# A change to a kernel

A Trainium2 kernel in Tile for eight cores. Each change is traced through the code before it is run; then its result is given, and at the end why.

## The inputs

From the reference program:

~~~python
kernel_name = 'mk_conv_preact_d2_conv_nchw96_cb91d3'
~~~

The reference program's inputs, by name, type and shape, before any split over the cores:

~~~text
x: bfloat16 [8, 96, 256, 256]
L0_conv_w_qkv: bfloat16 [288, 96]
L0_conv_w_proj: bfloat16 [96, 96]
L0_conv_gamma: bfloat16 [96]
L0_conv_beta: bfloat16 [96]
L1_conv_base_w: bfloat16 [96, 1, 5, 5]
L1_conv_base_b: bfloat16 [96]
L1_conv_base_scale: bfloat16 [1, 96, 1, 1]
L1_conv_wconv_w: bfloat16 [3, 384, 1, 5, 5]
L1_conv_wscale: bfloat16 [3, 1, 384, 1, 1]
~~~

## The kernel

This version passes the check below. Parts that the changes do not touch are left out, as marked.

~~~python
from contextlib import ExitStack
import numpy as np
import ml_dtypes
from concourse import mybir
import concourse.bass as bass
import concourse.tile as tile
BF = mybir.dt.bfloat16
F32 = mybir.dt.float32
A = mybir.AluOpType
AF = mybir.ActivationFunctionType
# ... lines 11 to 27 stand in the diff
    eye = np.eye(128)
    perm = np.zeros((96, 96))
    for h in range(8):
        for m in range(12):
            perm[h * 12 + m, m * 8 + h] = 1.0
    mask = np.zeros((96, 104))
    for c in range(96):
        for j in range(96):
            mask[c, j] = 1.0 if c // 12 == j % 8 else 0.0
        mask[c, 96 + c // 12] = 1.0
    hm = np.zeros((96, 8))
    for j in range(96):
        hm[j, j % 8] = 1.0
    cb = np.zeros((128, 128 + 96 + 104 + 8))
    cb[:, 0:128] = eye
    cb[:96, 128:224] = perm
    cb[:96, 224:328] = mask
    cb[:96, 328:336] = hm
    gm = np.zeros((96, 192), np.float32)
    for c in range(96):
        for d in range(96):
            gm[c, d] = 1.0 if c // 3 == d // 3 else 0.0
        gm[c, 96 + c] = 1.0
    return _bf(cb), gm
def dr(nc, a, name):
    return nc.inline_tensor(a, name=name)
def phase_a(tc, ins, xr, yr, st128, E, cst, wargs):
    from concourse.kernels.custom_comms.mesh import tile_mesh_allgather_device, tile_mesh_alltoall_device
    nc = tc.nc
    cb, gm = cst
    st_sb = st128[0:96, :]
    I128 = cb[:, 0:128]
    I96 = cb[0:96, 0:96]
    perm = cb[0:96, 128:224]
    mask = cb[0:96, 224:328]
# ... lines 63 to 71 stand in the diff
        with tc.sbuf_pool(name="wt", bufs=1) as wp:
            wq = wp.tile([96, 3, 96], BF, name="wq")
            nc.sync.dma_start(out=wq[:], in_=ins["L0_conv_w_qkv"][:, :].rearrange("(t o) c -> o t c", t=3))
            wpj = wp.tile([96, 96], BF, name="wpj")
            nc.sync.dma_start(out=wpj[:], in_=ins["L0_conv_w_proj"][:, :])
            WT32 = wp.tile([96, 288], F32, name="WT32")
            WpT = wp.tile([96, 96], BF, name="WpT")
            Wqk = wp.tile([97, 192], BF, name="Wqk")
            Wv = wp.tile([97, 96], BF, name="Wv")
            WqN = wp.tile([96, 97], BF, name="WqN")
            g32 = wp.tile([96, 193], F32, name="g32")
            with tc.psum_pool(name="p1w", bufs=1) as pw, tc.psum_pool(name="p1", bufs=4) as pp, \
                    tc.psum_pool(name="p1g", bufs=1) as pg, tc.sbuf_pool(name="s1", bufs=2) as s1, \
                    tc.psum_pool(name="p1b", bufs=2) as pb, tc.sbuf_pool(name="s1w", bufs=1) as s1w:
                pwt = pw.tile([96, 384], F32, name="pwt")
                for t in range(3):
                    nc.tensor.matmul(pwt[:, t * 96:t * 96 + 96], wq[:, t, :], perm if t < 2 else I96, start=True, stop=True)
                nc.tensor.matmul(pwt[:, 288:384], wpj[:], I96, start=True, stop=True)
                nc.vector.tensor_copy(WT32[:], pwt[:, 0:288])
                nc.vector.tensor_copy(WpT[:], pwt[:, 288:384])
                gram = pg.tile([128, 97], F32, name="gram")
                xins, xbt = {}, {}
                def load(wy):
                    if wy < 16:
                        xins[wy] = s1.tile([96, 4096], BF, name="xin")
                        nc.sync.dma_start(out=xins[wy][:], in_=x[0, :, 16 * wy:16 * wy + 16, :].rearrange("c r w -> c (r w)"))
                def reblock(wy):
                    if wy < 16:
                        xbt[wy] = s1.tile([96, 4096], BF, name="xb1")
                        nc.vector.tensor_copy(
                            xbt[wy][:].rearrange("c (X r w) -> c X r w", X=16, r=16),
                            xins.pop(wy)[:].rearrange("c (r X w) -> c X r w", X=16, r=16))
                        nc.scalar.dma_start(out=xs[:, wy, :], in_=xbt[wy][:])
                def transp(wy, i0):
                    for f in range(2):
                        pt = pp.tile([128, 4, 128], F32, name="pt")
                        for i in range(4):
                            n = i0 + 4 * f + i
                            nc.tensor.matmul(pt[:, i, 0:96], xbt[wy][:, n * 128:(n + 1) * 128], I96, start=True, stop=True)
                        dst = XT[i0 // 8][:, 0:96, :].rearrange("p c (i j) -> p i c j", j=16)[:, 4 * f:4 * f + 4, :, wy]
                        if (i0 // 4 + f) % 8 in (0, 1, 3, 4, 6):
                            nc.scalar.activation(dst, pt[:, :, 0:96], AF.Copy)
                        else:
                            nc.vector.tensor_copy(dst, pt[:, :, 0:96])
                def grams(wy, i0):
                    q = i0 // 8
                    for i in range(8):
                        idx = i * 16 + wy
                        nc.tensor.matmul(gram[:], XT[q][:, 0:128, idx], XT[q][:, 0:97, idx],
# ... lines 121 to 127 stand in the diff
                    for i0 in range(0, 32, 8):
                        transp(wy, i0)
# ... lines 130 to 135 stand in the diff
                        for k in range(8):
                            wb.step(wy // 8, 8 * (wy % 4) + k)
                while pend:
                    grams(*pend.pop(0))
                nc.vector.tensor_copy(g32[:, 0:97], gram[0:96, :])
                tmp = wp.tile([96, 96], F32, name="tmpd")
                nc.vector.tensor_tensor(tmp[:], g32[:, 0:96], gm[:, 96:192], A.mult)
                nc.vector.tensor_reduce(st_sb[:, 4:5], tmp[:], AX.X, A.add)
                nc.vector.tensor_copy(st_sb[:, 3:4], g32[:, 96:97])
                pgs = pw.tile([96, 2], F32, name="pwt")
                nc.tensor.matmul(pgs[:], gm[:, 0:96], st_sb[:, 3:5], start=True, stop=True)
                mv = wp.tile([96, 4], F32, name="mv")
                nc.vector.tensor_scalar(mv[:, 0:2], pgs[:], 1.0 / (3 * NPIX), None, A.mult)
                rstd, u = group_stats(nc, wp, mv[:, 0:1], mv[:, 1:2], "a")
                L = wp.tile([96, 97], F32, name="Lm")
                nc.vector.tensor_scalar(L[:, 0:96], gm[:, 96:192], rstd, None, A.mult)
                nc.vector.tensor_copy(L[:, 96:97], u)
                pa = pw.tile([97, 288], F32, name="pwt")
                nc.tensor.matmul(pa[:], L[:], WT32[:], start=True, stop=True)
                nc.vector.tensor_copy(Wqk[:], pa[:, 0:192])
                nc.vector.tensor_copy(Wv[:], pa[:, 192:288])
                pn = pw.tile([96, 97], F32, name="pwt")
                nc.tensor.matmul(pn[:], WT32[:, 0:96], L[:], start=True, stop=True)
                nc.vector.tensor_copy(WqN[:], pn[:])
            with tc.psum_pool(name="p2k", bufs=2) as pk, tc.psum_pool(name="p2g", bufs=1) as pg, \
                    tc.psum_pool(name="p2w", bufs=5) as pw, tc.sbuf_pool(name="s2", bufs=2) as s2, \
                    tc.sbuf_pool(name="s2b", bufs=1) as s2b, tc.sbuf_pool(name="s2q", bufs=5) as s4, \
# ... lines 163 to 173 stand in the diff
                NB = 2
                Ks = [s2b.tile([128, 8, 104], BF, name=f"Kb{i}") for i in range(NB)]
                for t in Ks:
                    nc.gpsimd.memset(t[:, :, 96:104], 1.0)
                gy = pg.tile([128, 193], F32, name="gy")
                G = {}
                groups = [(X, k) for X in range(16) for k in range(4)]
                NG = len(groups)
                def blk(gi, b):
                    return xbs[gi % NX][:, b * 128:(b + 1) * 128]
                def ldx(gi):
                    if gi < NG:
                        X, k = groups[gi]
                        nc.sync.dma_start(out=xbs[gi % NX][0:96, :].rearrange("c (w f) -> c w f", w=4),
                                          in_=xs[:, 4 * k:4 * k + 4, X * 256:X * 256 + 256])
                def sE(gi, h):
# ... lines 190 to 192 left out
                    for hf in range(2 * h, 2 * h + 2):
                        pq = pk.tile([128, 2, 192], F32, name="pq")
                        for b in range(2):
                            nc.tensor.matmul(pq[:, b, :], blk(gi, hf * 2 + b), Wqk[:], start=True, stop=True)
                        nc.scalar.activation(qk[:, 2 * hf:2 * hf + 2, :], pq[:], AF.Copy)
                def sSQ(gi):
# ... lines 199 to 201 left out
                    nc.vector.tensor_tensor(SQ[:], qf, qf, A.mult)
                def sTree(gi):
                    d = G[gi]
                    SQ = d["SQ"]
                    nc.gpsimd.tensor_tensor(SQ[:, :, 0:48], SQ[:, :, 0:48], SQ[:, :, 48:96], A.add)
                    nc.gpsimd.tensor_tensor(SQ[:, :, 0:24], SQ[:, :, 0:24], SQ[:, :, 24:48], A.add)
                    N2 = d["N2"] = s2.tile([128, 16, 8], F32, name="N2")
                    nc.gpsimd.tensor_tensor(N2[:], SQ[:, :, 0:8], SQ[:, :, 8:16], A.add)
                    nc.gpsimd.tensor_tensor(N2[:], N2[:], SQ[:, :, 16:24], A.add)
# ... lines 211 to 214 left out
                def sRK(gi):
# ... lines 216 to 218 left out
                    nc.scalar.activation(rk[:], LN[:, :, 1, :], AF.Exp, scale=-0.5)
                    nq = d["nq"] = s4.tile([128, 8, 8], F32, name="nq")
                    nc.scalar.activation(nq[:], LN[:, :, 0, :], AF.Exp, scale=0.5)
                def sK(gi):
# ... lines 223 to 225 left out
                    nc.vector.tensor_tensor(
                        K[:, :, 0:96].rearrange("p b (m h) -> p b m h", h=8),
                        d["qk"][:, :, 96:192].rearrange("p b (m h) -> p b m h", h=8),
                        rk[:].unsqueeze(2).broadcast_to([128, 8, 12, 8]), A.mult)
                def sB(gi):
# ... lines 231 to 233 left out
                    pG = pw.tile([128, 4, 104], F32, name="w")
                    for w in range(4):
                        for g in range(2):
                            idx = (2 * (X % 4) + g) * 16 + 4 * k + w
                            nc.tensor.matmul(pG[:, w, :], XT[X // 4][:, 0:128, idx], K[:, 2 * w + g, :], start=(g == 0), stop=(g == 1))
                    Gs = d["Gs"] = s2.tile([97, 416], BF, name="Gs")
                    nc.scalar.activation(Gs[:], pG[0:97].rearrange("p w f -> p (w f)"), AF.Copy)
                def sD1(gi):
                    d = G[gi]
                    pS = pw.tile([96, 4], F32, name="w")
                    pKV = pw.tile([96, 4, 104], F32, name="w")
# ... lines 245 to 248 left out
                    nc.vector.tensor_tensor(KVT[:], pKV[:], mask.unsqueeze(1).broadcast_to([96, 4, 104]), A.mult)
                    KS = d["KS"] = s2.tile([96, 4, 8], BF, name="KS")
                    nc.vector.scalar_tensor_tensor(KS[:], pS[:].unsqueeze(2).broadcast_to([96, 4, 8]), 1e-6,
                                                   hm.unsqueeze(1).broadcast_to([96, 4, 8]), A.add, A.mult)
                def sD2(gi):
                    d = G[gi]
                    pM = pw.tile([104, 4, 96], F32, name="w")
                    for w in range(4):
                        nc.tensor.matmul(pM[:, w, :], d["KVT"][:, w, :], WpT[:], start=True, stop=True)
                    pW = pw.tile([97, 32], F32, name="w")
# ... lines 259 to 263 left out
                def sF1(gi):
                    d = G[gi]
                    pD = pw.tile([128, 8, 8], F32, name="w")
# ... lines 267 to 269 left out
                    nc.vector.scalar_tensor_tensor(Dn[:], d["nq"][:], 256.0, pD[:], A.mult, A.add)
                def sF2(gi):
# ... lines 272 to 275 left out
                    nc.scalar.activation(rD[:], Dn[:], AF.Exp, scale=-1.0)
                def sQ(gi):
# ... lines 278 to 280 left out
                    nc.vector.tensor_tensor(
                        QS[:, :, 0:96].rearrange("p b (m h) -> p b m h", h=8),
                        d["qk"][:, :, 0:96].rearrange("p b (m h) -> p b m h", h=8),
                        rD[:].unsqueeze(2).broadcast_to([128, 8, 12, 8]), A.mult)
                def sQ2(gi):
                    d = G[gi]
                    nc.gpsimd.tensor_tensor(d["QS"][:, :, 96:104], d["nq"][:], d["rD"][:], A.mult)
                def sA(gi):
                    d = G[gi]
                    QTS = d["QTS"] = s2.tile([104, 8, 128], BF, name="QTS")
                    pT = pw.tile([104, 8, 128], BF, name="w")
# ... lines 292 to 294 left out
                def sC(gi):
                    d = G[gi]
                    X, k = groups[gi]
                    ydst = YT[X // 4][:, 0:96, :].rearrange("p c (g j) -> p j g c", j=16)
                    for hf in range(2):
                        pY = pw.tile([128, 4, 96], F32, name="w")
# ... lines 301 to 303 left out
                        nc.scalar.activation(ydst[:, j0:j0 + 2, g0:g0 + 2, :], pY[:].rearrange("p (w g) c -> p w g c", g=2), AF.Copy)
                def sZ(gi):
                    del G[gi]
                    X, k = groups[gi]
                    yt = YT[X // 4]
                    last4 = X % 4 == 3 and k == 3
                    for b in range(8):
                        w, g = b // 2, b % 2
                        idx = (2 * (X % 4) + g) * 16 + 4 * k + w
                        first = gi == 0 and b == 0
                        last = gi == NG - 1 and b == 7
                        nc.tensor.matmul(gy[:, 0:96], yt[:, :, idx], yt[:, 0:96, idx], start=first, stop=False)
                        nc.tensor.matmul(gy[:, 96:193], yt[:, :, idx], XT[X // 4][:, 0:97, idx], start=False, stop=last)
# ... lines 317 to 323 stand in the diff
                        f(gi)
                ldx(0), ldx(1)
                for t in range(NG + 6):
                    ldx(t + 2)
                    with tc.manual_schedule(engines={mybir.EngineType.PE, mybir.EngineType.Activation, mybir.EngineType.DVE}):
                        go(sSQ, t - 1)
                        go(lambda g: sE(g, 0), t)
                        go(sB, t - 3)
                        go(sA, t - 5)
                        go(sLN, t - 2)
                        go(lambda g: sE(g, 1), t)
                        go(sRK, t - 2)
                        go(sF1, t - 4)
                        go(sD1, t - 3)
                        go(sF2, t - 4)
                        go(sK, t - 2)
                        go(sQ, t - 4)
                        go(sZ, t - 6)
                        go(sC, t - 5)
                        go(sD2, t - 3)
                        go(sTree, t - 1)
# ... lines 345 to 351 stand in the diff
                nc.vector.tensor_reduce(st_sb[:, 1:2], tmp[:], AX.X, A.add)
# ... lines 353 to 360 stand in the diff
    o = pool.tile([96, 2, n], F32, name="gs_o" + nm)
    nc.vector.tensor_tensor(v[:, 0, :], mean, mean, A.mult)
    nc.vector.tensor_tensor(v[:, 1, :], msq, v[:, 0, :], A.subtract)
    nc.vector.tensor_scalar(v[:, 1, :], v[:, 1, :], 0.0, 1e-5, A.max, A.add)
    nc.scalar.activation(v[:, 1, :], v[:, 1, :], AF.Ln)
    nc.scalar.activation(o[:, 0, :], v[:, 1, :], AF.Exp, scale=-0.5)
    nc.vector.scalar_tensor_tensor(o[:, 1, :], mean, -1.0, o[:, 0, :], A.mult, A.mult)
    return o[:, 0, :], o[:, 1, :]
def const_b():
    T = np.zeros((125, 46 + 512), np.float32)
    Ar, Bc = T[:, :46].reshape(125, 2, 23), T[:, 46:].reshape(125, 16, 2, 16)
    for py in range(2):
        for ri in range(23):
# ... lines 374 to 381 left out
    for mx in range(16):
        for tx in range(2):
            for kx in range(16):
                sx, px = kx + 16 * tx - mx, mx % 2
                dx, sg = (sx + px) // 2, (-1) ** (px + (sx + px) % 2)
                for dy in range(5):
                    if 0 <= dx < 5:
                        for s in range(4):
                            Bc[s * 25 + dy * 5 + dx, mx, tx, kx] = sg if s % 2 else 1
                    if 0 <= sx - 2 < 5:
                        Bc[100 + dy * 5 + sx - 2, mx, tx, kx] = 1.0
# ... lines 393 to 400 left out
                        U[ys[a] * 16 + xs[b], a * 3 + b, oy * 16 + ox] = 0.5
    P = np.zeros((128, 4, 128), np.float32)
    R = np.zeros((128, 2, 2, 64), np.float32)
    for ky in range(8):
        for kx in range(16):
            k = ky * 16 + kx
            for dy in range(2):
                for dx in range(2):
                    P[k, dy * 2 + dx, (4 * dy + ky // 2) * 16 + 8 * dx + kx // 2] = 0.5
            if kx >= 4:
                R[k, ky // 4, 0, (ky % 4) * 16 + kx - 4] = 1.0
            else:
                R[k, ky // 4, 1, (ky % 4) * 16 + kx + 12] = 1.0
# ... lines 414 to 439 stand in the diff
        F = self.F = self.p.tile([125, 16, 2, 368], BF, name="F")
        A_ = self.T[:, 0:46].unsqueeze(1).unsqueeze(3).broadcast_to([125, 8, 46, 16])
        B_ = self.T[:, 46:558].rearrange("p (m t k) -> p m t k", m=16, t=2)
# ... lines 443 to 458 stand in the diff
        else:
            nc.vector.tensor_copy(dst, src)
        if k == 31:
            nc.scalar.dma_start(out=self.WD[:, tx], in_=self.WT[:])
def stats(tc, ins, E, gm, parx, pid, bcast):
    nc = tc.nc
    with tc.sbuf_pool(name="stp", bufs=1, reuse_waits="tile") as p, tc.psum_pool(name="stq", bufs=1, reuse_waits="tile") as pq:
        gb = p.tile([96, 2], BF, name="gb")
        nc.sync.dma_start(out=gb[:, 0:1], in_=ins["L0_conv_gamma"][:].unsqueeze(1))
        nc.sync.dma_start(out=gb[:, 1:2], in_=ins["L0_conv_beta"][:].unsqueeze(1))
        e = p.tile([96, 5, 8], F32, name="e")
        nc.vector.tensor_scalar(e[:], E[0:96, :, 0:5].rearrange("p b f -> p f b"), 1.0 / NPIX, None, A.mult)
        t = p.tile([96, 2], F32, name="tt")
        nc.vector.tensor_reduce(t[:], e[:, 0:2, :], AX.X, A.add)
        nc.vector.tensor_scalar(t[:], t[:], 0.125, None, A.mult)
        rs, u = group_stats(nc, p, t[:, 0:1], t[:, 1:2], "b")
        par = p.tile([96, 18], F32, name="par")
        a, bb = par[:, 0:1], par[:, 1:2]
        nc.vector.tensor_tensor(a, rs, gb[:, 0:1], A.mult)
        nc.vector.scalar_tensor_tensor(bb, u, gb[:, 0:1], gb[:, 1:2], A.mult, A.add)
        s12 = p.tile([96, 2, 8], F32, name="s12")
        w = p.tile([96, 2, 8], F32, name="w")
        sy, syy, syx, sx, sxx = (e[:, i, :] for i in range(5))
        nc.vector.scalar_tensor_tensor(w[:, 0, :], sy, a, sx, A.mult, A.add)
        nc.vector.tensor_scalar(s12[:, 0, :], w[:, 0, :], bb, None, A.add)
        nc.vector.scalar_tensor_tensor(w[:, 0, :], w[:, 0, :], 2.0, bb.broadcast_to([96, 8]), A.mult, A.add)
        nc.vector.scalar_tensor_tensor(w[:, 0, :], w[:, 0, :], bb, sxx, A.mult, A.add)
        nc.vector.tensor_scalar(w[:, 1, :], syy, a, None, A.mult)
        nc.vector.scalar_tensor_tensor(w[:, 1, :], syx, 2.0, w[:, 1, :], A.mult, A.add)
        nc.vector.scalar_tensor_tensor(s12[:, 1, :], w[:, 1, :], a, w[:, 0, :], A.mult, A.add)
        pg = pq.tile([96, 16], F32, name="pg2")
        nc.tensor.matmul(pg[:], gm[:, 0:96], s12[:].rearrange("p a b -> p (a b)"), start=True, stop=True)
        mv = p.tile([96, 16], F32, name="mv2")
        nc.vector.tensor_scalar(mv[:], pg[:], 1.0 / 3, None, A.mult)
# ... lines 493 to 501 stand in the diff
    R = lambda h, tx: cb[:, 1664 + (2 * h + tx) * 64:1664 + (2 * h + tx) * 64 + 64]
    O, L, H = 0, 1, 2
    with tc.sbuf_pool(name="bs", bufs=1, reuse_waits="tile") as sb, tc.sbuf_pool(name="bw", bufs=2, reuse_waits="tile") as sw, \
            tc.sbuf_pool(name="bo", bufs=3, reuse_waits="tile") as so, tc.sbuf_pool(name="bx", bufs=2, reuse_waits="tile") as sx, \
            ExitStack() as ctx:
        T1 = sb.tile([128, 10, 8, 18], BF, name="T1")
        T2 = sb.tile([128, 6, 8, 10], BF, name="T2")
# ... lines 509 to 533 stand in the diff
            for q in range(4):
                nc.vector.tensor_tensor(x2v[:, :, 8 * q:8 * q + 8, :], t[:, :, q, :].rearrange("p b (i j) -> p b i j", j=16),
                                        xt[:, :, q, cc, :].rearrange("p b (i j) -> p b i j", j=16), A.add)
# ... lines 537 to 545 stand in the diff
            Zv = ch[c]["Zv"]
            nc.vector.tensor_copy(E1[:, :, :, 1:16], Zv[:, :, 1].rearrange("p X (b j) -> p X b j", b=8)[:, :, :, 0:15])
            nc.vector.tensor_copy(S0[:, :, :, 0:15], Zv[:, :, 0].rearrange("p X (b j) -> p X b j", b=8)[:, :, :, 1:16])
        def low(c):
            d = ch[c]
            Zv = d["Zv"]
            W = lambda lev, ty, tx: Ws[c][:, tx, lev, ty, :]
            for h in range(2):
                p1 = pq.tile([128, 4, 8, 16], F32, name="sm")
                for k in range(4):
                    dy, dx = k // 2, k % 2
                    rhs = Zv.rearrange("p (A x) g f -> p A x g f", x=2)[:, 4 * h:4 * h + 4, dx, dy, :]
                    nc.tensor.matmul(p1[:].rearrange("p a b j -> p a (b j)"), P(dy, dx), rhs, start=(k == 0), stop=(k == 3))
                nc.scalar.activation(T1[:, 1 + 4 * h:5 + 4 * h, :, 1:17], p1[:], AF.Copy)
            yield
            p2 = pq.tile([128, 4, 8, 8], F32, name="sm")
            for k in range(4):
                dy, dx = k // 2, k % 2
                rhs = T1[:, 1:9, :, 1:17].rearrange("p (A x) b (j y) -> p A x b j y", x=2, y=2)[:, :, dx, :, :, dy]
                nc.tensor.matmul(p2[:], P(dy, dx), rhs, start=(k == 0), stop=(k == 3))
            nc.scalar.activation(T2[:, 1:5, :, 1:9], p2[:], AF.Copy)
            C1 = d["C1"] = sb.tile([128, 2, 9, 128], BF, name="C1")
            C2 = sb.tile([128, 5, 8, 9], BF, name="C2")
            pcs = []
            for a0 in range(0, 9, 3):
                pc = pq.tile([128, 3, 8, 17], F32, name="sm")
                pcs.append(pc)
                for k in range(4):
                    ty, tx = k // 2, k % 2
                    nc.tensor.matmul(pc[:], W(1, ty, tx), T1[:, a0 + tx:a0 + tx + 3, :, ty:ty + 17], start=(k == 0), stop=False)
                if a0 == 3:
                    p3 = pq.tile([128, 5, 8, 9], F32, name="sm")
                    for k in range(4):
                        ty, tx = k // 2, k % 2
                        nc.tensor.matmul(p3[:], W(2, ty, tx), T2[:, tx:tx + 5, :, ty:ty + 9], start=(k == 0), stop=(k == 3))
# ... lines 581 to 596 left out
        def outp(c, g, h, ob):
            d = ch[c]
            Zv, xg = d["Zv"], d["xg"]
            W = lambda ty, tx: Ws[c][:, tx, 0, ty, :]
            flat = lambda t: t.rearrange("p b j -> p (b j)")
            ps = pp.tile([128, 8, 8, 16], F32, name="ps")
            for part in range(2):
                for s in range(8):
                    X = 8 * h + s
                    todo = []
                    def add(lhsT, rhs, lo, hi, y0, y1):
                        todo.append((lhsT, rhs.rearrange("k (y x) -> k y x", x=16)[:, :, lo:hi], ps[:, s, y0:y1, lo:hi]))
                    if part == 0:
                        for tx in range(2):
                            Xt = X + tx
                            lo, hi = 8 * tx, 16
                            rlo, rhi = (0, 12) if tx == 0 else (12, 16)
                            if X == 15:
                                lo, hi, Xt = (0, 12, 15) if tx == 0 else (12, 16, 0)
                            z0, z1 = Zv[:, Xt, 0, :], Zv[:, Xt, 1, :]
                            if g == 0:
                                add(z0, W(0, tx), lo, hi, 0, 8)
                                add(z1, W(1, tx), lo, hi, 0, 8)
                                add(xg[:, Xt, 0, :], R(1, tx), rlo, rhi, 0, 4)
                                add(xg[:, Xt, 1, :], R(0, tx), rlo, rhi, 4, 8)
                            else:
                                add(z0, W(1, tx)[:, 64:128], lo, hi, 0, 4)
                                add(flat(E1[:, Xt]), W(0, tx)[:, 64:128], lo, hi, 0, 4)
                                add(z1, W(0, tx)[:, 0:64], lo, hi, 4, 8)
                                add(flat(S0[:, Xt]), W(1, tx)[:, 0:64], lo, hi, 4, 8)
                                add(xg[:, Xt, 0, :], R(0, tx), rlo, rhi, 0, 4)
                                add(xg[:, Xt, 1, :], R(1, tx), rlo, rhi, 4, 8)
                    else:
# ... lines 630 to 633 left out
                            xs_ = [(O, (X + 1) // 2, 0, 16)]
                        else:
                            xs_ = [(L, X // 2, 0, 4), (H, X // 2 + 1, 4, 16)]
                        for xc, X1, lo, hi in xs_:
                            if g == 0:
                                add(C1[:, 0, X1, :], U(L, xc)[:, 0:64], lo, hi, 0, 4)
                                add(C1[:, 1, X1, :], U(H, xc)[:, 64:128], lo, hi, 4, 8)
                            else:
                                add(C1[:, 0, X1, :], U(O, xc)[:, 64:128], lo, hi, 0, 4)
                                add(C1[:, 1, X1, :], U(O, xc)[:, 0:64], lo, hi, 4, 8)
                    for n, (l, r, o) in enumerate(todo):
                        nc.tensor.matmul(o, l, r, start=(part == 0 and n == 0 and s % 4 == 0), stop=(part == 1 and n == len(todo) - 1 and s % 4 == 3))
                if part == 0:
# ... lines 647 to 672 stand in the diff
                loadw(c + 1)
                next(lw)
                next(oa)
                next(lw)
                next(ob_)
# ... lines 678 to 694 stand in the diff
def pick_engines(src, dst, rank, n):
    from concourse.libnrt import get_dma_mask_from_physical
    m = get_dma_mask_from_physical(src, dst)
    e = [i for i in range(16) if m >> i & 1]
    k = (rank * n) % len(e)
    return sum(1 << i for i in (e + e)[k:k + n])
def send_root(tc, ld, src, stream, NE=4):
    from concourse.libnrt import PhysicalAddress, logical_to_physical_core_id
    with tc.collective(replica_groups=ALL8, shared_outs=[ld[:]], sems=1, stream=stream, alternate_barrier_sems=True) as cc:
        for arm in tc.SwitchCoreId([mybir.EngineType.Pool], n=256):
            rank = arm.logical % 8
            root = logical_to_physical_core_id(arm.logical - rank, arm.node_id_4, trn_type="TRN2")
            if rank:
                cc.remote_dma(ld[:, rank - 1, :], src, remote_sem=cc.sems[0], pid=PhysicalAddress.from_phys(root).pnc,
                              routing_id=arm.pa.rid, dma_engine_mask=pick_engines(arm.pa.phys, root, rank, NE))
            else:
                cc.wait_entry_barrier(synchronizes=[ld[:]])
                cc.wait_inc(cc.sems[0], 7 * NE, acquire=[ld[:]])
def kernel(tc, ins, outs):
    nc = tc.nc
    cbn, gmn = const_a()
    Fn, cb2n = const_b()
    nc.scalar.preload_act_table_set("natural_log_exp_and_others")
    pid = nc.sync.partition_id()
    DR = bass.MemoryType.DRAM
    with tc.sbuf_pool(name="cst", bufs=1) as cp, tc.tile_pool(name="xch", bufs=1, space=DR) as xd:
        cb = cp.tile([128, 336], BF, name="cb")
        nc.sync.dma_start(out=cb[:], in_=dr(nc, cbn, "c_cb")[:, :])
        gm = cp.tile([96, 192], F32, name="gmt")
        nc.sync.dma_start(out=gm[:], in_=dr(nc, gmn, "c_gm")[:, :])
# ... lines 725 to 758 stand in the diff
~~~

## The check

Each version is built for the chip and then run in the instruction-level simulator with its race detector on. The run must end, and the outputs must be finite and agree with the reference within bounds. A version can fail by a data race, a semaphore race, a deadlock, NaN or inf, wrong values, a read of memory that it has not written, or a refusal by the build. The simulator fills memory that was never written with NaN and refuses most reads of bytes that still belong to an earlier tile. Tile gives a tile its slot at its first write; tiles of one tag take their slots in the order in which the code first writes them, while other ready work may be reordered; a deadlock over slots is found when the kernel is built. The race detector takes semaphore waits and drains, with what follows from them, as order. Queue order serves between TensorE's matmuls and transposes, except in the row-tile case below; on another engine it does not order a compute instruction's write after an earlier compute instruction's read, whatever the distance. It also counts as data races, when nothing orders them, two engines on one PSUM bank and 32-partition quadrant, reads included; two matmuls from different row tiles of one tiling mode into one bank and quadrant; and two Pool instructions in which different Q7 cores both read or both write the same 16 partitions, the cores being counted from each operand's start partition. A wait on an engine's compute instruction covers its earlier compute instructions. Most reads of SBUF or PSUM bytes last written under another tensor's name are refused, padding included.

## Change 1, to the kernel above

~~~diff
--- before.py
+++ after.py
@@ -11,17 +11,13 @@
 AX = mybir.AxisListType
 ALL8 = [list(range(8))]
 NPIX = 65536
-NL = 3
+NL = 4
+NC = 13
+SLOTS = list(range(8, NC)) + list(range(8))
+PAIRS = [(8, 2), (10, 2), (12, 1), (0, 2), (2, 2), (4, 2), (6, 2)]
 def input_shard_spec():
     s = ("core_a", "core_b", "hbm")
-    return {
-        "x": (s, None, None, None),
-        "L1_conv_base_w": (s, None, None, None),
-        "L1_conv_base_b": (s,),
-        "L1_conv_base_scale": (None, s, None, None),
-        "L1_conv_wconv_w": (None, s, None, None, None),
-        "L1_conv_wscale": (None, None, s, None, None),
-    }
+    return {"x": (s, None, None, None)}
 def _bf(a):
     return np.ascontiguousarray(a, dtype=np.float32).astype(ml_dtypes.bfloat16)
 def const_a():
@@ -63,9 +59,11 @@
     hm = cb[0:96, 328:336]
     x = ins["x"]
     with tc.sbuf_pool(name="slots", bufs=1) as sp, tc.tile_pool(name="xsd", bufs=1, space=bass.MemoryType.DRAM) as dp:
-        XB = sp.tile([128, 4 * 97 + 31, 128], BF, name="xbig")
-        XT = [XB[:, 97 * q:97 * q + 128, :] for q in range(4)]
-        nc.gpsimd.memset(XB[:, 388:419, :], 0.0)
+        XB = sp.tile([128, 8 + 4 * 97 + 31, 128], BF, name="xbig")
+        XT = [XB[:, 8 + 97 * q:136 + 97 * q, :] for q in range(4)]
+        XS = [XB[:, 97 * q:97 * q + 8 * NC, :] for q in range(4)]
+        nc.gpsimd.memset(XB[:, 0:8, :], 0.0)
+        nc.gpsimd.memset(XB[:, 396:427, :], 0.0)
         for q in range(4):
             nc.gpsimd.memset(XT[q][:, 96, :], 1.0)
         xs = dp.tile([96, 16, 4096], BF, name="xs")
@@ -121,7 +119,6 @@
                                          start=(wy == 0 and i0 + i == 0), stop=(wy == 15 and i0 + i == 31))
                 load(0), load(1), reblock(0)
                 pend = []
-                wb = Weights(tc, ins, *wargs, s1w, pb, pw)
                 for wy in range(16):
                     load(wy + 2)
                     reblock(wy + 1)
@@ -130,6 +127,8 @@
                         pend.append((wy, i0))
                         if len(pend) > 2:
                             grams(*pend.pop(0))
+                    if wy == 0:
+                        wb = Weights(tc, *wargs, s1w, pb, pw)
                     if wy in (0, 8):
                         wb.table(wy // 8)
                     if wy % 8 >= 4:
@@ -163,11 +162,13 @@
                     tc.sbuf_pool(name="s2p", bufs=1) as s1p, tc.sbuf_pool(name="s2m", bufs=3) as s3:
                 NX = 7
                 xbs = [s2b.tile([97, 1024], BF, name=f"xb2_{i}") for i in range(NX)]
-                YB = s2b.tile([128, 128, 128], BF, name="ybig")
-                YT = [YB[:]] + XT[:3]
+                YB = s2b.tile([128, 136, 128], BF, name="ybig")
+                YT = [YB[:, 8:136, :]] + XT[:3]
+                YS = [YB[:, 0:8 * NC, :]] + XS[:3]
                 for t in xbs:
                     nc.gpsimd.memset(t[96:97, :], 1.0)
-                nc.gpsimd.memset(YB[:, 96:128, :], 0.0)
+                nc.gpsimd.memset(YB[:, 0:8, :], 0.0)
+                nc.gpsimd.memset(YB[:, 104:136, :], 0.0)
                 sel = s2b.tile([97, 1], BF, name="sel")
                 nc.gpsimd.memset(sel[:], 0.0)
                 nc.gpsimd.memset(sel[96:97, :], 1.0)
@@ -317,7 +318,7 @@
                     if last4 and gi < NG - 1:
                         send_y(X // 4)
                 def send_y(q):
-                    tile_mesh_alltoall_device(tc, yr[q][:], YT[q][:, 0:96, :].rearrange("p (s c) i -> p s (c i)", s=8),
+                    tile_mesh_alltoall_device(tc, yr[q][:], YS[q].rearrange("p (s c) i -> p s (c i)", s=8),
                                               replica_groups=ALL8, stream="x")
                 def go(f, gi):
                     if 0 <= gi < NG:
@@ -345,7 +346,7 @@
                         go(sQ2, t - 4)
                     if t % 8 == 7 and t < 32:
                         q = t // 8
-                        tile_mesh_alltoall_device(tc, xr[q][:], XT[q][:, 0:96, :].rearrange("p (s c) i -> p s (c i)", s=8),
+                        tile_mesh_alltoall_device(tc, xr[q][:], XS[q].rearrange("p (s c) i -> p s (c i)", s=8),
                                                   replica_groups=ALL8, stream="x")
                 nc.vector.tensor_copy(g32[:], gy[0:96, :])
                 nc.vector.tensor_tensor(tmp[:], g32[:, 0:96], gm[:, 96:192], A.mult)
@@ -353,8 +354,9 @@
                 nc.vector.tensor_copy(st_sb[:, 0:1], g32[:, 192:193])
                 nc.vector.tensor_tensor(tmp[:], g32[:, 96:192], gm[:, 96:192], A.mult)
                 nc.vector.tensor_reduce(st_sb[:, 2:3], tmp[:], AX.X, A.add)
-                tile_mesh_allgather_device(tc, E[:], st128[:], "R P F -> S P R F", replica_groups=ALL8, stream="e")
-                send_y(3)
+                with tc.manual_schedule(engines={mybir.EngineType.Pool}):
+                    tile_mesh_allgather_device(tc, E[:], st128[:], "R P F -> S P R F", replica_groups=ALL8, stream="e")
+                    send_y(3)
 def group_stats(nc, pool, mean, msq, nm):
     n = mean.shape[-1]
     v = pool.tile([96, 2, n], F32, name="gs_v" + nm)
@@ -414,26 +416,30 @@
     cb = np.concatenate([U.reshape(128, -1), P.reshape(128, -1), R.reshape(128, -1)], 1)
     return _bf(T), _bf(cb)
 class Weights:
-    def __init__(self, tc, ins, WD, cb, Td, p, pp, pq):
+    def __init__(self, tc, WD, cb, Td, wsrc, pid, p, pp, pq):
         nc = self.nc = tc.nc
         self.p, self.pp, self.WD, self.n = p, pp, WD, 0
-        w36 = p.tile([36, 4, 25], BF, name="w36")
-        s36 = p.tile([36, 4], BF, name="s36")
-        bw = p.tile([12, 25], BF, name="bw")
-        bs = p.tile([12, 1], BF, name="bs")
+        N = 3 * NC
+        w = p.tile([N, 4, 25], BF, name="w39")
+        sc = p.tile([N, 4], BF, name="s39")
+        bw = p.tile([NC, 25], BF, name="bw")
+        bs = p.tile([NC, 1], BF, name="bs")
         self.T = p.tile([125, 558], BF, name="Ttab")
+        wcP, scP, bwP, bsP = wsrc
+        own = bass.ds(pid * NC, NC)
         nc.scalar.dma_start(out=self.T[:], in_=Td[:, :])
-        nc.scalar.dma_start(out=w36[:], in_=ins["L1_conv_wconv_w"][:, :, 0, :, :].rearrange("l (c s) y x -> (l c) s (y x)", s=4))
-        nc.scalar.dma_start(out=s36[:], in_=ins["L1_conv_wscale"][:, 0, :, 0, 0].rearrange("l (c s) -> (l c) s", s=4))
-        nc.scalar.dma_start(out=bw[:], in_=ins["L1_conv_base_w"][:, 0, :, :].rearrange("c y x -> c (y x)"))
-        nc.scalar.dma_start(out=bs[:], in_=ins["L1_conv_base_scale"][0, :, 0, 0].unsqueeze(1))
-        W = p.tile([36, 125], BF, name="W36")
+        for l in range(3):
+            nc.sync.dma_start(out=w[l * NC:(l + 1) * NC].rearrange("c s t -> c (s t)"), in_=wcP[l, own, :])
+            nc.sync.dma_start(out=sc[l * NC:(l + 1) * NC], in_=scP[l, own, :])
+        nc.sync.dma_start(out=bw[:], in_=bwP[own, :])
+        nc.sync.dma_start(out=bs[:], in_=bsP[own, :])
+        W = p.tile([N, 125], BF, name="W39")
         nc.gpsimd.memset(W[:], 0.0)
-        nc.gpsimd.tensor_tensor(W[:, 0:100].rearrange("p (s t) -> p s t", s=4), w36[:], s36[:].unsqueeze(2).broadcast_to([36, 4, 25]), A.mult)
-        nc.gpsimd.tensor_tensor(W[0:12, 100:125], bw[:], bs[:].broadcast_to([12, 25]), A.mult)
-        pt = pq.tile([125, 36], F32, name="pwt")
-        nc.tensor.matmul(pt[:], W[:], cb[0:36, 0:36], start=True, stop=True)
-        self.WR = p.tile([125, 36], BF, name="WR")
+        nc.gpsimd.tensor_tensor(W[:, 0:100].rearrange("p (s t) -> p s t", s=4), w[:], sc[:].unsqueeze(2).broadcast_to([N, 4, 25]), A.mult)
+        nc.gpsimd.tensor_tensor(W[0:NC, 100:125], bw[:], bs[:].broadcast_to([NC, 25]), A.mult)
+        pt = pq.tile([125, N], F32, name="pwt")
+        nc.tensor.matmul(pt[:], W[:], cb[0:N, 0:N], start=True, stop=True)
+        self.WR = p.tile([125, N], BF, name="WR")
         nc.vector.tensor_copy(self.WR[:], pt[:])
     def table(self, tx):
         nc = self.nc
@@ -443,16 +449,16 @@
         Fv = F[:].rearrange("p m a (r k) -> p m (a r) k", k=16)
         for h in range(2):
             nc.gpsimd.tensor_tensor(Fv[:, 8 * h:8 * h + 8], A_, B_[:, 8 * h:8 * h + 8, tx, :].unsqueeze(2).broadcast_to([125, 8, 46, 16]), A.mult)
-        self.WT = self.p.tile([128, 12, 3, 2, 128], BF, name="WT")
+        self.WT = self.p.tile([128, NC, 3, 2, 128], BF, name="WT")
     def step(self, tx, k):
         nc = self.nc
         ty, my, h = k // 16, k // 2 % 8, k % 2
         pw = self.pp.tile([128, 8, 64], F32, name="pwb")
         o = (8 * ty - my + 7) * 16
         for mx in range(8):
-            nc.tensor.matmul(pw[:, mx, 0:36], self.F[:, 8 * h + mx, my % 2, o:o + 128], self.WR[:], start=True, stop=True)
+            nc.tensor.matmul(pw[:, mx, 0:3 * NC], self.F[:, 8 * h + mx, my % 2, o:o + 128], self.WR[:], start=True, stop=True)
         dst = self.WT[:, :, :, ty, my * 16 + h * 8:my * 16 + h * 8 + 8].rearrange("p c l m -> p l c m")
-        src = pw[:, :, 0:36].rearrange("p m (l c) -> p l c m", c=12)
+        src = pw[:, :, 0:3 * NC].rearrange("p m (l c) -> p l c m", c=NC)
         self.n += 1
         if self.n % 2:
             nc.scalar.activation(dst, src, AF.Copy)
@@ -493,9 +499,9 @@
         r2, n2 = group_stats(nc, p, mv[:, 0:8], mv[:, 8:16], "c")
         nc.vector.tensor_copy(par[:, 2:10], r2)
         nc.vector.tensor_copy(par[:, 10:18], n2)
-        nc.sync.dma_start(out=parx[:], in_=par[:])
-        nc.sync.dma_start(out=bcast[:], in_=parx[bass.ds(pid * 12, 12), :].rearrange("c f -> (c f)").partition_broadcast(128))
-def phase_b(tc, ins, xr, yr, WD, cb, par, bias, emit, stats_):
+        nc.sync.dma_start(out=parx[8:104], in_=par[:])
+        nc.sync.dma_start(out=bcast[:], in_=parx[bass.ds(pid * NC, NC), :].rearrange("c f -> (c f)").partition_broadcast(128))
+def phase_b(tc, ins, xr, yr, WD, cb, par_, bias, emit, stats_):
     nc = tc.nc
     U = lambda a, b: cb[:, (a * 3 + b) * 128:(a * 3 + b + 1) * 128]
     P = lambda dy, dx: cb[:, 1152 + (dy * 2 + dx) * 128:1152 + (dy * 2 + dx + 1) * 128]
@@ -509,25 +515,30 @@
         E1 = sb.tile([128, 16, 8, 16], BF, name="E1")
         S0 = sb.tile([128, 16, 8, 16], BF, name="S0")
         ch, io, Ws = {}, {}, {}
-        def load(p):
-            if p < 6:
-                for a in "xy":
-                    io[a, p] = sx.tile([128, 8, 4, 2, 128], BF, name=a + "t")
+        pid_a = nc.scalar.partition_id()
+        def load(a, p):
+            if p < 7:
+                c0, n = PAIRS[p]
+                kw = {"cond": pid_a > 0} if p > 2 else {}
+                t = io[a, p] = (sx if a == "y" else sb).tile([128, 8, 4, 2, 128], BF, name=a + "t")
                 for q in range(4):
-                    for a, r in (("x", xr), ("y", yr)):
-                        nc.scalar.dma_start(out=io[a, p][:, :, q].rearrange("p b c i -> p b (c i)"), in_=r[q][:, :, p * 256:(p + 1) * 256])
-        def loadw(c):
-            if c < 12:
-                Ws[c] = sw.tile([128, 2, 3, 2, 128], BF, name="Wc")
-                nc.scalar.dma_start(out=Ws[c][:], in_=WD[:, :, c])
+                    src = (xr if a == "x" else yr)[q][:, :, c0 * 128:(c0 + n) * 128]
+                    nc.scalar.dma_start(out=t[:, :, q, 0:n].rearrange("p b c i -> p b (c i)"), in_=src, **kw)
+        def loadw(li):
+            if li < NC:
+                Ws[li] = sw.tile([128, 2, 3, 2, 128], BF, name="Wc")
+                kw = {"cond": pid_a > 0} if li > 4 else {}
+                nc.scalar.dma_start(out=Ws[li][:], in_=WD[:, :, SLOTS[li]], **kw)
         def prep(c):
-            if c >= 12:
+            if c >= NC:
                 return
-            d, cc = ch.setdefault(c, {}), c % 2
-            xt, yt = io["x", c // 2], io["y", c // 2]
+            d = ch.setdefault(c, {})
+            p, cc = (c // 2, c % 2) if c < 5 else ((c + 1) // 2, (c + 1) % 2)
+            xt, yt = io["x", p], io["y", p]
+            par = par_[:, SLOTS[c]:SLOTS[c] + 1, :]
             t = yt[:, :, :, cc, :]
-            nc.vector.tensor_scalar(t[:, 0:5], t[:, 0:5], par[:, c, 0:1], par[:, c, 1:2], A.mult, A.add)
-            nc.scalar.activation(t[:, 5:8], t[:, 5:8], AF.Identity, scale=par[:, c, 0:1], bias=par[:, c, 1:2])
+            nc.vector.tensor_scalar(t[:, 0:5], t[:, 0:5], par[:, 0, 0:1], par[:, 0, 1:2], A.mult, A.add)
+            nc.scalar.activation(t[:, 5:8], t[:, 5:8], AF.Identity, scale=par[:, 0, 0:1], bias=par[:, 0, 1:2])
             x2 = d["x2"] = sw.tile([128, 32, 128], BF, name="x2")
             Z = d["Z"] = sw.tile([128, 32, 128], BF, name="Z")
             x2v = x2[:].rearrange("p i (b j) -> p b i j", b=8)
@@ -537,9 +548,9 @@
             for b in range(8):
                 zb, xb = Z[:, :, b * 16:b * 16 + 16], x2[:, :, b * 16:b * 16 + 16]
                 if b % 3 == 1:
-                    nc.scalar.activation(zb, xb, AF.Identity, scale=par[:, c, 2 + b:3 + b], bias=par[:, c, 10 + b:11 + b])
+                    nc.scalar.activation(zb, xb, AF.Identity, scale=par[:, 0, 2 + b:3 + b], bias=par[:, 0, 10 + b:11 + b])
                 else:
-                    nc.vector.tensor_scalar(zb, xb, par[:, c, 2 + b:3 + b], par[:, c, 10 + b:11 + b], A.mult, A.add)
+                    nc.vector.tensor_scalar(zb, xb, par[:, 0, 2 + b:3 + b], par[:, 0, 10 + b:11 + b], A.mult, A.add)
             d["Zv"] = Z[:].rearrange("p (X g) f -> p X g f", g=2)
             d["xg"] = x2[:].rearrange("p (X g) f -> p X g f", g=2)
         def shifted(c):
@@ -647,26 +658,25 @@
                     yield
             ns = 8 if h == 0 else 7
             dst = ob[:, :, 4 + 128 * h:4 + 128 * h + 16 * ns].rearrange("p y (s x) -> p s y x", x=16)
-            nc.scalar.activation(dst, ps[:, 0:ns], AF.Identity, bias=bias[:, c:c + 1])
+            nc.scalar.activation(dst, ps[:, 0:ns], AF.Identity, bias=bias[:, SLOTS[c]:SLOTS[c] + 1])
             if h == 1:
-                nc.vector.tensor_scalar(ob[:, :, 244:256], ps[:, 7, :, 0:12], bias[:, c:c + 1], None, A.add)
-                nc.vector.tensor_scalar(ob[:, :, 0:4], ps[:, 7, :, 12:16], bias[:, c:c + 1], None, A.add)
+                nc.vector.tensor_scalar(ob[:, :, 244:256], ps[:, 7, :, 0:12], bias[:, SLOTS[c]:SLOTS[c] + 1], None, A.add)
+                nc.vector.tensor_scalar(ob[:, :, 0:4], ps[:, 7, :, 12:16], bias[:, SLOTS[c]:SLOTS[c] + 1], None, A.add)
             yield
         for t in (T1, T2):
             nc.vector.memset(t[:], 0.0)
         nc.vector.memset(E1[:, :, :, 0], 0.0)
         nc.vector.memset(S0[:, :, :, 15], 0.0)
-        load(0)
+        load("x", 0)
+        load("y", 0)
         loadw(0)
         stats_()
-        load(1)
         pp = ctx.enter_context(tc.psum_pool(name="bp", bufs=2, reuse_waits="tile"))
         pq = ctx.enter_context(tc.psum_pool(name="bq", bufs=4, reuse_waits="tile"))
-        order = {mybir.EngineType.PE, mybir.EngineType.Activation, mybir.EngineType.DVE}
-        with tc.manual_schedule(engines=order):
+        with tc.manual_schedule(engines={mybir.EngineType.PE, mybir.EngineType.Activation, mybir.EngineType.DVE}):
             prep(0)
-        for c in range(12):
-            with tc.manual_schedule(engines=order):
+            load("y", 1)
+            for c in range(NC):
                 obs = [so.tile([128, 8, 256], BF, name="ob") for _ in range(2)]
                 lw = low(c)
                 oa, ob_ = outp(c, 0, 0, obs[0]), outp(c, 0, 1, obs[0])
@@ -678,17 +688,20 @@
                 next(lw)
                 next(oa)
                 next(ob_)
-            emit(c, 0, obs[0])
-            with tc.manual_schedule(engines=order):
+                emit(c, 0, obs[0])
                 shifted(c)
                 prep(c + 1)
-                if c % 2 == 0 and c:
-                    load(c // 2 + 1)
                 for h in range(2):
                     o = outp(c, 1, h, obs[1])
                     next(o)
                     next(o)
-            emit(c, 1, obs[1])
+                emit(c, 1, obs[1])
+                if c + 1 in (1, 3, 4, 6, 8, 10):
+                    p = (c + 1) // 2 + 1 if c + 1 < 4 else (c + 2) // 2 + 1
+                    if c + 1 == 4:
+                        p = 3
+                    load("x", p)
+                    load("y", p + 1)
 def store_rows(eng, dst, g, h, src, **kw):
     f = 1024 * (1 + h) if g == 0 else 3072 * h
     eng.dma_start(out=dst.rearrange("b (j y) x -> b j (y x)", j=16)[:, :, f:f + 1024], in_=src, **kw)
@@ -725,34 +738,45 @@
         st128 = cp.tile([128, 8], F32, name="st")
         nc.gpsimd.memset(st128[:], 0.0)
         E = cp.tile([128, 8, 8], F32, name="E")
-        bcast = cp.tile([128, 12, 18], F32, name="bcast")
-        bias16 = cp.tile([128, 12], BF, name="bias16")
-        nc.sync.dma_start(out=bias16[:], in_=ins["L1_conv_base_b"][:].partition_broadcast(128))
-        bias = cp.tile([128, 12], F32, name="bias")
+        bcast = cp.tile([128, NC, 18], F32, name="bcast")
+        bias16 = cp.tile([128, NC], BF, name="bias16")
+        bias = cp.tile([128, NC], F32, name="bias")
+        wcP = xd.tile([3, 104, 100], BF, name="wcP")
+        scP = xd.tile([3, 104, 4], BF, name="scP")
+        bwP = xd.tile([104, 25], BF, name="bwP")
+        bsP = xd.tile([104, 1], BF, name="bsP")
+        bbP = xd.tile([104, 1], BF, name="bbP")
+        for lo in (0, 8):
+            n = 96 if lo else 8
+            nc.gpsimd.dma_start(out=wcP[:, lo:lo + n, :], in_=ins["L1_conv_wconv_w"][:, 0:4 * n, 0, :, :].rearrange("l (c s) y x -> l c (s y x)", s=4))
+            nc.gpsimd.dma_start(out=scP[:, lo:lo + n, :], in_=ins["L1_conv_wscale"][:, 0, 0:4 * n, 0, 0].rearrange("l (c s) -> l c s", s=4))
+            nc.gpsimd.dma_start(out=bwP[lo:lo + n, :], in_=ins["L1_conv_base_w"][0:n, 0, :, :].rearrange("c y x -> c (y x)"))
+            nc.gpsimd.dma_start(out=bsP[lo:lo + n, :], in_=ins["L1_conv_base_scale"][0, 0:n, 0, 0].unsqueeze(1))
+            nc.gpsimd.dma_start(out=bbP[lo:lo + n, :], in_=ins["L1_conv_base_b"][0:n].unsqueeze(1))
+        nc.sync.dma_start(out=bias16[:], in_=bbP[bass.ds(pid * NC, NC), :].rearrange("c f -> (c f)").partition_broadcast(128))
         nc.vector.tensor_copy(bias[:], bias16[:])
-        xr = [xd.tile([128, 8, 1536], BF, name=f"xr{q}") for q in range(4)]
-        yr = [xd.tile([128, 8, 1536], BF, name=f"yr{q}") for q in range(4)]
-        parx = xd.tile([96, 18], F32, name="parx")
-        WD = xd.tile([128, 2, 12, 3, 2, 128], BF, name="WD")
-        phase_a(tc, ins, xr, yr, st128, E, (cb, gm), (WD, cb, dr(nc, Fn, "c_F")))
+        xr = [xd.tile([128, 8, 128 * NC], BF, name=f"xr{q}") for q in range(4)]
+        yr = [xd.tile([128, 8, 128 * NC], BF, name=f"yr{q}") for q in range(4)]
+        parx = xd.tile([104, 18], F32, name="parx")
+        nc.sync.dma_start(out=parx[0:8, 0:8], in_=st128[0:8, :])
+        nc.sync.dma_start(out=parx[0:8, 8:16], in_=st128[0:8, :])
+        nc.sync.dma_start(out=parx[0:8, 16:18], in_=st128[0:8, 0:2])
+        WD = xd.tile([128, 2, NC, 3, 2, 128], BF, name="WD")
+        phase_a(tc, ins, xr, yr, st128, E, (cb, gm), (WD, cb, dr(nc, Fn, "c_F"), (wcP, scP, bwP, bsP), pid))
         with tc.sbuf_pool(name="wtp", bufs=1, reuse_waits="tile") as wp:
             cb2 = wp.tile([128, 1152 + 512 + 256], BF, name="cb2")
             nc.sync.dma_start(out=cb2[:], in_=dr(nc, cb2n, "c_cb2")[:, :])
-            outs_d = outs if isinstance(outs, dict) else {}
-            if not outs_d:
-                land = [wp.tile([128, 7, 1024], BF, name=f"land{i}") for i in range(NL)]
+            land = [wp.tile([128, 7, 1024], BF, name=f"land{i}") for i in range(NL)]
             unit = [0]
-            def emit(c, g, ob):
+            def emit(li, g, ob):
+                c, o = SLOTS[li], outs[0]
                 for h in range(2):
                     src = ob[:, 4 * h:4 * h + 4, :].rearrange("p y x -> p (y x)")
-                    if outs_d:
-                        store_rows(nc.sync, outs_d["o"][:, c], g, h, src)
-                        continue
                     k = unit[0] = unit[0] + 1
                     ld = land[k % NL]
                     send_root(tc, ld, src, ("o", k % NL))
-                    o = outs[0]
-                    store_rows(nc.sync, o[:, c], g, h, src, cond=(pid == 0))
+                    if c >= 8:
+                        store_rows(nc.sync, o[:, c - 8], g, h, src, cond=(pid == 0))
                     for r in range(1, 8):
-                        store_rows(nc.sync, o[:, 12 * r + c], g, h, ld[:, r - 1, :], cond=(pid == 0))
+                        store_rows(nc.sync, o[:, NC * r - 8 + c], g, h, ld[:, r - 1, :], cond=(pid == 0))
             phase_b(tc, ins, xr, yr, WD, cb2, bcast, bias, emit, lambda: stats(tc, ins, E, gm, parx, pid, bcast))
~~~

### Trace

1. The hunks, in order.
   - Constants: `NL` 3→4, `NC = 13`, `SLOTS`, `PAIRS`; only `x` stays sharded.
   - XB grows to 427 rows. Windows `XS[q]` of 104 rows start 8 before `XT[q]`; rows 0:8 and 396:427 are zeroed.
   - `Weights` is built after `wy == 0`'s transposes.
   - YB has 136 rows, with `YS`; both all-to-alls send 104 rows.
   - The gather and `send_y(3)` run under a Pool manual schedule.
   - `Weights`: 39 rows, DRAM copies `wcP`, `scP`, `bwP`, `bsP`, slices at `pid * NC`; WT and PSUM views use 13.
   - `parx` has 104 rows; the broadcast takes 13.
   - phase_b: `load(a, p)` and `loadw(li)` get `cond`; "xt" moves to `sb` (bufs=1); "yt" keeps 2 slots; the bias is indexed by `SLOTS`.
   - The loop becomes one manual schedule with `emit` inside and a new load timetable.
   - kernel: padded DRAM tiles, `parx` zero rows, 4 lands, new output indices.

2. Channel map. Padded row = channel + 8, and core r owns padded rows 13r to 13r+12. Core 0 has slots 8..12 as channels 0..4; slots 0..7 are padding. Core 1 slot 0 is channel 5, and core 7 slot 12 is 91−8+12 = 95. Total 5 + 7·13 = 96. The store uses `NC * r - 8 + c` and, for root, `c - 8` only if `c >= 8`. These agree.

3. XB windows. XT[0] is rows 8..135, and XS[0] is 0..103, so channels 0..95 fall at 8..103. XT[3] begins at 299, its ones row is 395, and the zero tail starts at 396 and ends at 427. XS[1] starts at row 97, which is XT[0] index 89: finite channels 89..95 and the ones row, sent only as core 0 padding. Can YT[1] = XT[0] overwrite those rows before XS[1] leaves? XS[1] is traced at t = 15, while `sC` first writes YT[1] at t = 16 + 5 = 21. Tile sees the read of the same tile first and orders the write behind it. XS[2] (t = 23) precedes YT[2] (t = 37), and XS[3] (t = 31) precedes YT[3] (t = 53). YS[0] reads rows 0:8 from the new memset. Closed.

4. `Weights`. `wcP` rows 0:8 come from the `lo = 0` copy and 8:104 from `lo = 8`, so every row is written under that name by DMA. `pid` comes from `nc.sync.partition_id()`, and each use of it is on `nc.sync`. The matmul takes W [39,125] against the 39×39 identity and fills [125,39]. In `step`, 39 of 64 columns are written and `pw[:, :, 0:3 * NC]` reads just those; the tile is 8·64·4 = 2048 bytes, one bank. `F` is built by `table(0)` in the same trip, after the constructor. W's memset and two products are on Pool through one tile; Tile supplies those waits. The copies read the full arrays, which fits dropping them from the shard spec. Closed.

5. `parx`. Rows 0:8 get columns 0:8, 8:16 and 16:18 from zeroed `st128`, before phase_a is traced. Rows 8:104 get `par`. Core 0's broadcast rows 0..12 are thus all written. Later writes of `st128` wait as ordinary write-after-read dependences. Closed.

6. Space in phase_b. The fourth land adds 14336 bytes; "xt" drops one slot of 8·4·2·128·2 = 16384. Visible pools: lands 57344, cb2 3840, sb about 33.7K, sw 2·19456 = 38912, ob 12288, yt 32768, constants about 3K. This is near 182K, under 208 KiB. Phase_a's second stage grows by 4096 with allocations in omitted lines, so its total cannot be formed. Its first stage gains 2048 in XB and 1536 in WT.

7. Load timetable.
   - Before the loop: x0, y0, y1.
   - End of c=0: `c + 1 = 1`, p = 1, x1 and y2. `prep(1)`, the last reader of x0, came earlier in c=0.
   - End of c=2: p = 2, x2 and y3. End of c=3: the override gives p = 3, x3 and y4.
   - End of c=5: 7//2+1 = 4, x4 and y5. End of c=7: x5, y6. End of c=9: x6; y7 fails `p < 7`.
   - Needs: `prep(4)` in c=3 uses pair 2, `prep(5)` in c=4 uses pair 3, `prep(12)` in c=11 uses p = 6, cc = 1.
   
   Each load is traced before its first reader and after the last reader of the slot it takes. Pair 2 fills only `0:n` = `0:1`, and c=4 uses cc = 0. On the Activation queue a load waits for reads traced earlier, so no cycle shows. Closed for cores 1 to 7.

8. The conditional loads. `kw = {"cond": pid_a > 0} if p > 2 else {}` is passed to the only DMA filling the tile. On core 0 `pid_a > 0` is false from p = 3 on. Who then writes the tile on core 0? A new `t = io[a, p] = ....tile(...)` is made; no memset or other writer of it ahead of `prep`'s read is printed. Y tiles alternate over two slots in the order y0, y1, y2, y3, so y3 takes the slot of y1. `prep` had rewritten y1 in place for c=2 and c=3, so core 0's bytes there were last written under y1. x3 likewise takes the single "xt" slot from x2.

9. Is the unfilled tile read on core 0? `prep(c + 1)` has no condition on the core. In c=4, `prep(5)` gives p = (5+1)//2 = 3, cc = 0 and runs `nc.vector.tensor_scalar(t[:, 0:5], t[:, 0:5], par...)` on y3, with an Activation read of `t[:, 5:8]`; then x3 goes into the `tensor_tensor`. The zero parameters of slot 0 make the product harmless, but they do not stop the operand from being read. The padding outputs never reach `outs`, but the check refuses the read itself, whatever becomes of the result.

10. Weights take the same route. `if li > 4` makes `Ws[5]` conditional. With bufs=2 it takes the slot of `Ws[3]`, and `low(5)` reads it in `W(1, ty, tx)`. On core 0 that is another stale read, later than `prep(5)`. The other use of `cond`, `pid == 0` on stores, skips writes to `outs` that no later instruction reads, so it does not share this problem.

11. The remaining places. `emit` within the manual schedule puts sends on Pool, not among the listed engines; the block's engines only fix PE, Activation and DVE order. 13·2·2 = 52 units run over four lands, each rewrite going through `send_root`'s collective with `wait_entry_barrier(synchronizes=[ld[:]])` and the 28-count wait (7·4) on root. Every core issues the same 52 calls. The Pool manual schedule keeps the gather before `send_y(3)`, and neither depends on the other. No earlier failure appears.

12. Weighing. The first fault is on core 0 in trip c=4: y3 (or x3) read while its slot still holds y1's (or x2's) bytes. It does not depend on timing, only on a skipped DMA not counting as a write of the tile. Were the skipped DMA taken as a write, the stale values would be finite and the outputs right, which is the remaining chance of a pass. The phase_a total and the collectives' builder rules are smaller uncertainties. The forecast is a refused read of another tile's data.

Verdict before the run: it reads memory that it has not written, or goes out of bounds (chance of passing: 27 in 100).

### Result

The version read memory that it had not written, or went out of bounds.

~~~text
concourse.bass_interp.WorkerFailure: Worker process crashed during simulation: 1 (exit code 1)
Worker 1 raised RuntimeError: Attempt to read data for sbuf tensor yt_15693 (id: 1091) accessed memory that's potentially conflicting with
- yt_10457 (line 523, id: 1066)
~~~

## Trying a fix

Steps 8 and 9: `yt_15693` (id 1091) is read over bytes of `yt_10457` (id 1066, line 523), which fits y3 over y1; the worker's core is not named. In this fix core 0's padding loads write their tiles. Step 10 shows the same slip in `loadw`, so both `cond` arguments go.

~~~diff
--- before.py
+++ after.py
@@ -516,18 +516,15 @@
         S0 = sb.tile([128, 16, 8, 16], BF, name="S0")
         ch, io, Ws = {}, {}, {}
-        pid_a = nc.scalar.partition_id()
         def load(a, p):
             if p < 7:
                 c0, n = PAIRS[p]
-                kw = {"cond": pid_a > 0} if p > 2 else {}
                 t = io[a, p] = (sx if a == "y" else sb).tile([128, 8, 4, 2, 128], BF, name=a + "t")
                 for q in range(4):
                     src = (xr if a == "x" else yr)[q][:, :, c0 * 128:(c0 + n) * 128]
-                    nc.scalar.dma_start(out=t[:, :, q, 0:n].rearrange("p b c i -> p b (c i)"), in_=src, **kw)
+                    nc.scalar.dma_start(out=t[:, :, q, 0:n].rearrange("p b c i -> p b (c i)"), in_=src)
         def loadw(li):
             if li < NC:
                 Ws[li] = sw.tile([128, 2, 3, 2, 128], BF, name="Wc")
-                kw = {"cond": pid_a > 0} if li > 4 else {}
-                nc.scalar.dma_start(out=Ws[li][:], in_=WD[:, :, SLOTS[li]], **kw)
+                nc.scalar.dma_start(out=Ws[li][:], in_=WD[:, :, SLOTS[li]])
         def prep(c):
             if c >= NC:
~~~

Every x, y and weight tile now gets its bytes on all cores before `prep` and `low` read them. The sources exist: the all-to-alls send all 104 rows, and `WD` holds all 13 slots. Core 0's padding is finite and its output is never stored. No tile or count grows. The remaining risks are the half-filled pair `(12, 1)`, of which only the filled half is read, and a later race in the sends that the early stop hid. Chance of passing: 77 in 100.

The patched version passed the check.

The run confirms that unconditional loads pass the check; the patched version was not run on a chip. It cures the refused reads by writing each tile's read part on core 0 too. "No tile or count grows" is false of executed transfers: core 0 now runs 32 x and y loads and 8 weight loads that it skipped. That part of the change is given up. The `loadw` hunk was not tested alone.

## Why change 1 failed

The rule comes from the check: most reads of SBUF or PSUM bytes last written under another tensor's name are refused. The refused read bears out that a DMA skipped at run time writes nothing. In the kernel before the change, `load(p)` and `loadw(c)` had no `cond`, so each new tile was filled on every core before `prep` and `low` read it.

By the code a chip's results would not have suffered: core 0 holds finite old data, `parx[0:8]` is zero, and its slots 0..7 are stored nowhere, since root stores its own result only under `c >= 8`. Not run on a chip.

The trace in hindsight. The forecast was right, and steps 8 and 9 decided it. The refused read bears out step 12's reading that a skipped DMA does not count as a write. Step 10's `Ws[5]` in the slot of `Ws[3]`, and step 8's x3 over x2, follow the same rule; the patched version has neither, because those loads now run on every core. Step 6 left the second-stage total open, and step 12 counted it as a smaller uncertainty; the patched version passed with it unchanged.

To carry over. When a load gets a runtime condition, check on the core that skips it whether a later read that this core still runs touches bytes of the tile that nothing else has written under its name. The slot may still hold another tile's bytes, or bytes never written.
